# A change to a kernel

A Trainium2 kernel in Tile. Each change is traced through the code before it is run; then its result is given, and at the end why.

## The inputs

From the reference program:

~~~python
kernel_name = 'mk_macaron_d4_jaxref_r8_ad53f2'
~~~

The reference program's inputs, by name, type and shape:

~~~text
L0_attn_input_data: float32 [1, 2048, 128]
L0_attn_qk: float32 [128, 128]
L0_attn_ov: float32 [128, 128]
L0_ffn_W: float32 [128, 128]
L0_ffn_b: float32 [128]
L0_ffn_V_r: float32 [128, 32]
L0_ffn_C: float32 [128, 32]
L1_attn_a: float32 [32, 64]
L1_attn_b: float32 [32, 64]
L1_attn_c: float32 [32, 64]
L1_ffn_w12: float32 [8, 512, 128]
L1_ffn_w3: float32 [8, 128, 256]
L1_ffn_gate_w: float32 [8, 128]
L2_attn_Wq: float32 [128, 128]
L2_attn_bq: float32 [128]
L2_attn_Wk: float32 [128, 128]
L2_attn_bk: float32 [128]
L2_attn_Wv: float32 [128, 128]
L2_attn_bv: float32 [128]
L2_attn_Wo: float32 [128, 128]
L2_attn_bo: float32 [128]
L2_ffn_w_gate: int32 [384, 128]
L2_ffn_w_up: int32 [384, 128]
L2_ffn_w_down: int32 [128, 384]
L3_attn_Wq: float32 [128, 128]
L3_attn_bq: float32 [128]
L3_attn_Wk: float32 [128, 128]
L3_attn_bk: float32 [128]
L3_attn_Wv: float32 [128, 128]
L3_attn_bv: float32 [128]
L3_attn_Wo: float32 [128, 128]
L3_attn_bo: float32 [128]
L3_ffn_q_w: float32 [128, 128]
L3_ffn_k_w: float32 [128, 128]
L3_ffn_v_w: float32 [128, 128]
L3_ffn_out_w: float32 [128, 128]
L3_ffn_gate_w: float32 [128, 128]
L3_ffn_gate_b: float32 [128]
L3_ffn_scale_w: float32 [16, 8]
L3_ffn_n1_g: float32 [128]
L3_ffn_n1_b: float32 [128]
L3_ffn_n2_g: float32 [128]
L3_ffn_n2_b: float32 [128]
L3_ffn_moe_gate_w: float32 [128, 8]
L3_ffn_moe_gate_b: float32 [8]
L3_ffn_w1: float32 [8, 128, 256]
L3_ffn_b1: float32 [8, 256]
L3_ffn_ln_g: float32 [8, 256]
L3_ffn_ln_b: float32 [8, 256]
L3_ffn_w2: float32 [8, 256, 128]
L3_ffn_b2: float32 [8, 128]
L3_ffn_res_scale: float32 [8]
~~~

## The kernel

This version passes the check below. Parts that the changes do not touch are left out, as marked.

~~~python
import math
from contextlib import ExitStack
import numpy as np
import concourse.bass as bass
import concourse.tile as tile
from concourse import mybir
from concourse._compat import with_exitstack
from concourse.masks import make_identity
F32 = mybir.dt.float32
F32R = mybir.dt.float32r
I32 = mybir.dt.int32
U32 = mybir.dt.uint32
AF = mybir.ActivationFunctionType
ALU = mybir.AluOpType
AX = mybir.AxisListType
PSUM = bass.MemoryType.PSUM
DRAM = bass.MemoryType.DRAM
P = 128
S = 2048
D = 128
NT = S // P
CW = 512
NC = S // CW
TC = CW // P
E = 8
NH = 16
HD = 8
NG = 4
NEG = -1.0e30
NK = 32
KD = 64
NP = NK // 2
NK_SCAN = 4
XT = (S - 1) // P
WTN = 516
@with_exitstack
def tile_macaron(ctx: ExitStack, tc: tile.TileContext, a: dict, out: bass.AP):
# ... lines 38 to 45 left out
        src = a[name] if src is None else src
# ... lines 47 to 56 left out
    order = {"pinned": False, "mode": "free"}
    def pin(ins):
        if order["pinned"]:
# ... lines 60 to 65 stand in the diff
    make_identity(nc, ident)
    anti = const.tile([P, P], F32, name="anti")
# ... lines 68 to 87 left out
    nc.gpsimd.iota(iota_i, pattern=[[1, E]], base=0, channel_multiplier=0)
    iota = const.tile([P, E], F32, name="iota")
# ... lines 90 to 92 left out
    before = const.tile([P, P], F32, name="before")
# ... lines 94 to 99 left out
    nc.gpsimd.iota(iota_pi, pattern=[[1, P]], base=0, channel_multiplier=0)
    iota_p = const.tile([P, P], F32, name="iota_p")
    nc.vector.tensor_copy(iota_p, iota_pi)
    iota_x = iota_p[:, 0 : E + XT]
    token_i = const.tile([P, NT], I32, name="token_i")
    nc.gpsimd.iota(token_i, pattern=[[P, NT]], base=0, channel_multiplier=1)
# ... lines 106 to 108 left out
    nc.gpsimd.iota(pidx_i, pattern=[[0, 1]], base=0, channel_multiplier=1)
    pidx = const.tile([P, 1], F32, name="pidx")
    nc.vector.tensor_copy(pidx, pidx_i)
    nc.vector.tensor_single_scalar(pidx_i, pidx_i, E - 1, op=ALU.bitwise_and)
    pidx8 = const.tile([P, 1], F32, name="pidx8")
    nc.vector.tensor_copy(pidx8, pidx_i)
    kr_in = []
    for n in ("shift", "aT", "bT", "cT"):
        kr_in.append(const.tile(list(a[n].shape), F32, name=n))
        loads[len(kr_in) % 2].dma_start(out=kr_in[-1], in_=a[n])
    x = const.tile([P, NT, D], F32, name="x")
    for c in range(NC):
        loads[c % 2].dma_start(
            out=x[:, c * TC : (c + 1) * TC, :],
            in_=a["x"][c * CW : (c + 1) * CW, :].rearrange("(t p) d -> p t d", p=P),
# ... lines 124 to 159 stand in the diff
        return v[:, c * TC : (c + 1) * TC, :]
    def layernorm_chunk(src, dst, c):
        norm(tiles_of(src, c), tiles_of(dst, c))
    def layernorm(src, dst):
# ... lines 164 to 177 left out
    def bias_to_x(c, row):
        xs = x[:, c * TC : (c + 1) * TC, :]
# ... lines 180 to 186 stand in the diff
            for t in range(TC):
                i = c * TC + t
                mm(ps[:, t, :], lhsT[:, i * P : (i + 1) * P], weight)
            add_to_x(c, ps, scale)
    def top2(pool, logits):
        NT = logits.shape[1]
# ... lines 193 to 196 left out
        def wide(v):
            return v.unsqueeze(2).to_broadcast([P, NT, E])
        idx = iota.unsqueeze(1).to_broadcast([P, NT, E])
# ... lines 200 to 222 stand in the diff
            _, xnT = normed(psum)
            for c in range(NC):
                bias_to_x(c, w["l0_b"])
            project_to_x(psum, xnT, w["weff"], 0.5)
    def l0_weights(pool):
# ... lines 228 to 230 left out
        with tc.tile_pool(name="l0w_ps", bufs=1, space=PSUM) as psum:
# ... lines 232 to 237 left out
        scale = 1.0 / math.sqrt(D)
# ... lines 239 to 260 left out
                pr = sb.tile([P, S], F32, tag="pr", name="pr")
# ... lines 262 to 266 left out
                    sc = ps_s.tile([P, half], F32, tag="sc", name="sc")
# ... lines 268 to 297 left out
                po = ps_1.tile([P, D], F32, tag="po", name="po")
# ... lines 299 to 333 left out
            A = mats.tile([P, NP, KD], F32, tag="A", name="A")
# ... lines 335 to 369 left out
                    A2 = mats.tile([P, NP, KD], F32, tag="A", name="A")
# ... lines 371 to 452 left out
            sb1 = es.enter_context(tc.tile_pool(name="m1", bufs=1))
# ... lines 454 to 459 left out
            logits = sb1.tile([P, NT, E], F32, name="logits")
# ... lines 461 to 479 left out
                    po = psum.tile([P, TC, D], F32, tag="po", name="po")
# ... lines 481 to 499 left out
    def ring(name, tag="w", shape=(P, CW), bufs=10):
        return pools["ring"].tile(list(shape), F32, tag=tag, name=name, bufs=bufs)
    def wide_tile(name):
        return ring(name, "pr", (P, WTN), 11)
    def banks(name):
        return pools["sc"].tile([P, 2, CW], F32, tag="sc", name=name)
    def bank(name):
        if order["mode"] == "drain":
            return banks(name)[:, 0, :]
        return pools["tp"].tile([P, CW], F32, tag="tp", name=name)
    def out_bank(name):
# ... lines 511 to 517 stand in the diff
            evac(dst, src)
    def queue():
        turn["q"] += 1
        return nc.scalar if order["mode"] in ("free", "fill") and turn["q"] % 2 else nc.sync
    def chain(tasks):
        for task in tasks:
# ... lines 524 to 526 left out
        for task in tasks:
            for _ in task:
                pass
    def four(ps):
        return ps.rearrange("p (t d) -> p t d", d=D)
    def normed_chunk(c, xn, xnT):
        norm(tiles_of(x, c), xn, on_act=order["mode"] != "drain")
        yield 2
        ps = bank("xn_tp")
# ... lines 536 to 539 left out
    def l2_chunk(c, w):
        HB = 3
        xn = ring("xn_t", "xn_t", (P, TC, D), 2)
        xc = ring("xc")
        yield from normed_chunk(c, xn, xc)
        hid = []
        for hb in range(HB):
            ps = banks("gu")
            mm(ps[:, 0, :], w["l2_wgT"][:, hb * P : (hb + 1) * P], xc)
            mm(ps[:, 1, :], w["l2_wuT"][:, hb * P : (hb + 1) * P], xc)
            h = ring("hid")
            if order["mode"] == "free":
                nc.scalar.activation(h, ps[:, 0, :], AF.Silu, scale=1.0)
# ... lines 553 to 561 stand in the diff
        for t in range(TC):
            for hb in range(HB):
                mm(po[:, t * P : (t + 1) * P], hid[hb][:, t * P : (t + 1) * P], w["l2_wdT"][:, hb, :],
                   start=hb == 0, stop=hb == HB - 1)
        add_to_x(c, four(po), 0.5)
        yield 1
    class Heads:
        causal = False
# ... lines 570 to 575 stand in the diff
            yield from self.project(which, c, hi.bitcast(F32R), lo.bitcast(F32R))
            parts = (hi, lo, lo, hi) if which == "q" else (hi, lo)
            d = (dq if which == "q" else dk)[c]
            for n, part in enumerate(parts):
                queue().dma_start(out=d[:, n * HD : (n + 1) * HD, :], in_=part)
            if which == "q":
# ... lines 582 to 598 stand in the diff
            yield from self.send("k", c)
            if c == 0:
                yield from self.send("q", 0)
        def value(self, c):
# ... lines 603 to 607 left out
            dst = va_flat[:, c * TC : (c + 1) * TC, 0 : NH * (HD + 1)].rearrange(
                "p t (h r) -> p t h r", r=HD + 1
            )[:, :, :, 0:HD]
            self.put_values(dst, ps.rearrange("p (t h d) -> p t h d", t=TC, d=HD))
            self.valued.add(c)
            yield 1
        def query(self, c):
# ... lines 615 to 635 stand in the diff
            self.xnT[c] = ring("xnT", "xnT", (P, CW), 4)
            yield from normed_chunk(c, xn, self.xnT[c])
        def project(self, which, c, hi, lo):
            tables = list(self.tables(c))
            cols = self.wp[self.pre + "_bcol"]
            n = 0 if which == "q" else 2
            ps = banks("pj")
            for k, half in enumerate("AB"):
# ... lines 644 to 660 stand in the diff
        def finish(self, c, ctxT):
            ps = bank("proj")
            for t in range(TC):
                mm(ps[:, t * P : (t + 1) * P], ctxT[:, t * P : (t + 1) * P], self.wp[self.pre + "_o"])
            add_to_x(c, four(ps), 1.0)
            yield 1
    class GatedHeads(Heads):
# ... lines 668 to 672 left out
        def normed(self, c):
            self.rows[c] = ring("rows", "rows", (P, TC, D), 4)
            self.xnT[c] = ring("xnT", "xnT", (P, CW), 4)
            yield from normed_chunk(c, self.rows[c], self.xnT[c])
        def project(self, which, c, hi, lo):
# ... lines 678 to 684 stand in the diff
                yield 1
                ps = bank("sg_ps")
# ... lines 687 to 694 stand in the diff
        def put_values(self, dst, ps):
            put(dst, ps)
        def finish(self, c, ctxT):
            w = self.w
            ps = bank("g_ps")
# ... lines 700 to 725 stand in the diff
                nc.sync.dma_start(
                    out=qp[j * KD : j * KD + KR + 2, :, :].bitcast(F32),
# ... lines 728 to 761 stand in the diff
                transpose(
                    pt[:, t * P : (t + 1) * P], mt[:, t, :, :].rearrange("p s h -> p (s h)")
                )
            mT = small.tile([8, CW], F32R, tag="h_mT", name="h_mT")
            nc.scalar.copy(mT, pt)
            for s in range(4):
                r = (s % 2) * KD + KR
                nc.sync.dma_start(
                    out=qp[r : r + 2, s // 2, :].bitcast(F32), in_=mT[2 * s : 2 * s + 2, :].bitcast(F32)
                )
        outs = {}
        weighted = {}
        def weight(u, kb, p):
            qc, g = u
            qp, _ = queries[u]
            diag = causal and kb >= qc * TC
            off = (kb - qc * TC) * P if diag else 0
            tiles = []
            for j in range(2):
                sc = pools["tp"].tile([P, CW], F32, tag="tp", name="st")
                r = slice(j * KD, (j + 1) * KD)
                mm(sc[:, off:], kp[r, 2 * g + p, kb * P : (kb + 1) * P], qp[r, p, off:])
# ... lines 784 to 790 stand in the diff
                nc.scalar.activation(pr[:, off:CW], sc[:, off:], AF.Exp, scale=A.scale)
                weighted.setdefault((u, kb), []).append(pr)
        def accumulate(u, kb, part):
            qc, g = u
            nkb = (qc + 1) * TC if causal else NT
            off = (kb - qc * TC) * P if causal and kb >= qc * TC else 0
            lo, hi = max(off, part * CW // 2), (part + 1) * CW // 2
# ... lines 798 to 810 left out
        def close(u):
            qc, g = u
# ... lines 813 to 818 left out
            for t in range(TC):
# ... lines 820 to 827 stand in the diff
            if g == NG - 1:
                yield 1
                ctx_c = contexts.pop(qc)
# ... lines 831 to 833 left out
                ctxT = ring("ctxT")
                nc.scalar.copy(ctxT, ps)
# ... lines 836 to 851 stand in the diff
        last = None
# ... lines 853 to 875 stand in the diff
                if w:
                    weight(*w, p)
                if s:
                    score(*s, p)
# ... lines 880 to 906 stand in the diff
        A.current = False
        left = [task for _, task in sorted(waiting, key=lambda e: e[0])]
        for c in range(followed, NC):
            left += follow(c)
# ... lines 911 to 917 left out
    def bc(row, n):
        return row.unsqueeze(1).to_broadcast([P, n, row.shape[1]])
    def col(v, n=E):
        return v.unsqueeze(2).to_broadcast([P, v.shape[1], n])
    class Experts:
        F = 256
        FB = F // P
        NX = E + XT
# ... lines 926 to 928 left out
        def small_tile(self, shape, name, dtype=F32):
            return pools["x1"].tile(list(shape), dtype, tag=name, name=name)
        def begin(self):
            self.rank = self.small_tile([P, NT], "rank")
# ... lines 933 to 940 stand in the diff
            w, sb = self.w, pools["x2"]
            rank, chosen, oh, rw, count = self.rank, self.chosen, self.oh, self.rw, self.count
# ... lines 943 to 950 stand in the diff
            )
            ps = bank("xx_tp")
            for t in range(TC):
                transpose(ps[:, t * P : (t + 1) * P], xc[:, t, :])
            xT = ring("xT")
            put(xT, ps)
            yield 1
            pl = bank("pl")[:, 0 : TC * E].rearrange("p (t e) -> p t e", e=E)
# ... lines 959 to 999 stand in the diff
            first_wts = []
            for s in range(E):
                first_wts.append(wide_tile("wt"))
                nc.sync.dma_start(out=first_wts[s], in_=a["b3_wt"][s * P : (s + 1) * P, :])
            finish_all(carried)
            for c in range(NC):
                bias_to_x(c, w["b3_n2b"])
            F, FB, NX = self.F, self.FB, self.NX
            rank, chosen, oh, count = self.rank, self.chosen, self.oh, self.count
# ... lines 1009 to 1067 stand in the diff
            def turned(b):
                s0, n = groups[b]
                sel = ring("sel", "ctx_c", (P, TC, D), 2)[0 : 2 * E, :, :].bitcast(F32R)
# ... lines 1071 to 1093 left out
            def first_product(b):
                s0, n = groups[b]
                g = made[b]
                mv = sb.tile([P, TC, 2], F32, tag="mv", name="mv", bufs=2)
                ps = banks("ph")
                ph = [ps[:, k // 2, k % 2 * F : (k % 2 + 1) * F] for k in range(n)]
                for k in range(n):
# ... lines 1101 to 1113 stand in the diff
                s0, n = groups[b]
                g = made[b]
                g["hT"] = [ring("hT") for _ in range(FB)]
                pts = [bank("h_tp") for _ in range(FB)]
# ... lines 1118 to 1127 left out
            def second_product(b):
                s0, n = groups[b]
                g = made.pop(b)
                po = out_bank("po")
                for k in range(n):
                    out_k = po[:, k * P : (k + 1) * P]
                    mm(out_k, g["sel"][:, k, :], b_2, stop=False)
                    for fb in range(FB):
# ... lines 1136 to 1142 stand in the diff
                )
            order["pinned"] = True
            turned(0)
            first_product(0)
            for b in range(len(groups)):
# ... lines 1148 to 1151 left out
                if more:
# ... lines 1153 to 1175 stand in the diff
            return [chain([tail(NC - 1), *after(NC - 1)])]
    def l3_weights(pool):
# ... lines 1178 to 1185 left out
        with tc.tile_pool(name="b3bias", bufs=1) as tmp:
# ... lines 1187 to 1196 left out
    og = dram.tile([(E + XT) * P, D], F32, name="og")
    rest = dram.tile([KD, CW], F32, name="rest")
    dk = [dram.tile([NH, 2 * HD, CW], F32, name=f"dk{c}") for c in range(NC)]
# ... lines 1200 to 1209 left out
        kp = pool.tile([P, NH // 2, S], F32R, name="kp")
# ... lines 1211 to 1246 left out
    kp, va_flat, qps = head_buffers(heads)
    pools["ring"] = ctx.enter_context(tc.tile_pool(name="ring", bufs=1))
    pools["x1"] = ctx.enter_context(tc.tile_pool(name="x1", bufs=1))
    pools["x2"] = ctx.enter_context(tc.tile_pool(name="x2", bufs=1))
    pools["tp"] = ctx.enter_context(tc.tile_pool(name="tp_ps", bufs=3, space=PSUM))
    pools["sc"] = ctx.enter_context(tc.tile_pool(name="sc_ps", bufs=2, space=PSUM))
    pools["av"] = ctx.enter_context(tc.tile_pool(name="av_ps", bufs=1, space=PSUM))
# ... lines 1254 to 1258 left out
    rope2, rope3 = RopeHeads("l2", w2, False), RopeHeads("l3", w3, True)
    gated = [GatedHeads(w3) for _ in range(2)]
    experts = [Experts(w3, g) for g in gated]
# ... lines 1262 to 1271 stand in the diff
    w = np.asarray(w)
    return w.reshape(*w.shape[:-1], NH, HD)[..., order].reshape(w.shape)
# ... lines 1274 to 1283 left out
    same = list(range(HD))
# ... lines 1285 to 1311 left out
    for pre, nm, t, oa, ob in (
        ("l2", "L2_attn", False, same, swap), ("l3", "L3_attn", True, odd_a, odd_b),
    ):
# ... lines 1315 to 1340 left out
        ], axis=2).reshape(E * P, WTN),
# ... lines 1342 to 1357 left out
~~~

## The check

Each version is built for the chip and then run in the instruction-level simulator with its race detector on. The run must end, and the outputs must be finite and agree with the reference within bounds. A version can fail by a data race, a semaphore race, a deadlock, NaN or inf, wrong values, a read of memory that it has not written, or a refusal by the build. The simulator fills memory that was never written with NaN and refuses most reads of bytes that still belong to an earlier tile. Tile gives a tile its slot at its first write; tiles of one tag take their slots in the order in which the code first writes them, while other ready work may be reordered; a deadlock over slots is found when the kernel is built. The race detector takes semaphore waits and drains, with what follows from them, as order. Queue order serves between TensorE's matmuls and transposes, except in the row-tile case below; on another engine it does not order a compute instruction's write after an earlier compute instruction's read, whatever the distance. It also counts as data races, when nothing orders them, two engines on one PSUM bank and 32-partition quadrant, reads included; two matmuls from different row tiles of one tiling mode into one bank and quadrant; and two Pool instructions in which different Q7 cores both read or both write the same 16 partitions, the cores being counted from each operand's start partition. A wait on an engine's compute instruction covers its earlier compute instructions. Most reads of SBUF or PSUM bytes last written under another tensor's name are refused, padding included.

## Change 1, to the kernel above

~~~diff
--- before.py
+++ after.py
@@ -60,6 +60,16 @@
             tc.keep_in_program_order(ins)
     def mm(dst, lhsT, rhs, start=True, stop=True):
         pin(nc.tensor.matmul(dst, lhsT=lhsT, rhs=rhs, start=start, stop=stop))
+    class Ordered:
+        def __getattr__(self, name):
+            method = getattr(nc.vector, name)
+            def call(*args, **kw):
+                ins = method(*args, **kw)
+                if order["mode"] in ("core", "drain"):
+                    tc.keep_in_program_order(ins)
+                return ins
+            return call
+    vec = Ordered()
     def transpose(dst, src):
         pin(nc.tensor.transpose(dst, src, ident))
     ident = const.tile([P, P], F32, name="ident")
@@ -124,36 +134,36 @@
         )
     def inv_sqrt(pool, var, shape, tag):
         v = pool.tile(shape, F32, tag=tag + "_v", name=tag + "_v")
-        nc.vector.tensor_scalar_add(v, var, 1e-5)
+        vec.tensor_scalar_add(v, var, 1e-5)
         g = pool.tile(shape, I32, tag=tag + "_g", name=tag + "_g")
-        nc.vector.tensor_single_scalar(g, v.bitcast(I32), 1, op=ALU.logical_shift_right)
-        nc.vector.tensor_scalar(g, g, -1.0, float(0x5F3759DF), ALU.mult, ALU.add)
+        vec.tensor_single_scalar(g, v.bitcast(I32), 1, op=ALU.logical_shift_right)
+        vec.tensor_scalar(g, g, -1.0, float(0x5F3759DF), ALU.mult, ALU.add)
         r = pool.tile(shape, F32, tag=tag + "_r", name=tag + "_r")
         prev = g.bitcast(F32)
         for _ in range(3):
             h = pool.tile(shape, F32, tag=tag + "_h", name=tag + "_h")
-            nc.vector.tensor_tensor(h, prev, prev, ALU.mult)
-            nc.vector.scalar_tensor_tensor(h, h, -0.5, v, ALU.mult, ALU.mult)
-            nc.vector.scalar_tensor_tensor(r, h, 1.5, prev, ALU.add, ALU.mult)
+            vec.tensor_tensor(h, prev, prev, ALU.mult)
+            vec.scalar_tensor_tensor(h, h, -0.5, v, ALU.mult, ALU.mult)
+            vec.scalar_tensor_tensor(r, h, 1.5, prev, ALU.add, ALU.mult)
             prev = r
         return r
     def norm(src, dst, on_act=False):
         stats = small.tile([P, TC, 6], F32, tag="ln_stats", name="ln_stats")
         mv = small.tile([P, TC, 2], F32, tag="ln_mv", name="ln_mv")
         for t in range(TC):
-            nc.vector.bn_stats(stats[:, t, :], src[:, t, :])
-            nc.vector.bn_aggr(mv[:, t, :], stats[:, t, :])
+            vec.bn_stats(stats[:, t, :], src[:, t, :])
+            vec.bn_aggr(mv[:, t, :], stats[:, t, :])
         rstd = inv_sqrt(small, mv[:, :, 1], [P, TC], "ln")
         if on_act:
             nb = small.tile([P, TC], F32, tag="ln_nb", name="ln_nb")
-            nc.vector.scalar_tensor_tensor(nb, mv[:, :, 0], -1.0, rstd, ALU.mult, ALU.mult)
+            vec.scalar_tensor_tensor(nb, mv[:, :, 0], -1.0, rstd, ALU.mult, ALU.mult)
         for t in range(TC):
             if on_act:
                 nc.scalar.activation(
                     dst[:, t, :], src[:, t, :], AF.Identity, bias=nb[:, t : t + 1], scale=rstd[:, t : t + 1]
                 )
             else:
-                nc.vector.tensor_scalar(
+                vec.tensor_scalar(
                     dst[:, t, :], src[:, t, :], mv[:, t, 0:1], rstd[:, t : t + 1], ALU.subtract, ALU.mult
                 )
     def tiles_of(v, c):
@@ -180,7 +190,7 @@
         nc.gpsimd.tensor_tensor(xs, xs, row.unsqueeze(1).to_broadcast([P, TC, D]), ALU.add)
     def add_to_x(c, ps, scale):
         xs = x[:, c * TC : (c + 1) * TC, :]
-        nc.vector.scalar_tensor_tensor(xs, ps, scale, xs, ALU.mult, ALU.add)
+        vec.scalar_tensor_tensor(xs, ps, scale, xs, ALU.mult, ALU.add)
     def project_to_x(psum, lhsT, weight, scale):
         for c in range(NC):
             ps = psum.tile([P, TC, D], F32, tag="tp", name="proj")
@@ -200,23 +210,23 @@
         idx8 = iota8.unsqueeze(1).to_broadcast([P, NT, E])
         def first_max(values, n):
             m, i, oh, w = t2("m" + n), t2("i" + n), t3("oh" + n), t3("w")
-            nc.vector.tensor_reduce(m, values, AX.X, ALU.max)
-            nc.vector.tensor_tensor(w, values, wide(m), ALU.is_equal)
-            nc.vector.scalar_tensor_tensor(w, w, -float(E), idx8, ALU.mult, ALU.add)
-            nc.vector.tensor_reduce(i, w, AX.X, ALU.min)
-            nc.vector.tensor_tensor(oh, wide(i), idx, ALU.is_equal)
+            vec.tensor_reduce(m, values, AX.X, ALU.max)
+            vec.tensor_tensor(w, values, wide(m), ALU.is_equal)
+            vec.scalar_tensor_tensor(w, w, -float(E), idx8, ALU.mult, ALU.add)
+            vec.tensor_reduce(i, w, AX.X, ALU.min)
+            vec.tensor_tensor(oh, wide(i), idx, ALU.is_equal)
             return m, i, oh
         m1, i1, oh1 = first_max(logits, "1")
         rest = t3("rest")
-        nc.vector.scalar_tensor_tensor(rest, oh1, NEG, logits, ALU.mult, ALU.add)
+        vec.scalar_tensor_tensor(rest, oh1, NEG, logits, ALU.mult, ALU.add)
         m2, i2, oh2 = first_max(rest, "2")
         e, den = t2("e"), t2("den")
-        nc.vector.tensor_tensor(e, m2, m1, ALU.subtract)
+        vec.tensor_tensor(e, m2, m1, ALU.subtract)
         nc.scalar.activation(e, e, AF.Exp)
-        nc.vector.tensor_scalar_add(den, e, 1.0)
+        vec.tensor_scalar_add(den, e, 1.0)
         p1, p2 = t2("p1"), t2("p2")
-        nc.vector.reciprocal(p1, den)
-        nc.vector.tensor_tensor(p2, e, p1, ALU.mult)
+        vec.reciprocal(p1, den)
+        vec.tensor_tensor(p2, e, p1, ALU.mult)
         return (p1, i1, oh1), (p2, i2, oh2)
     def l0_ffn(w):
         with tc.tile_pool(name="l0f_ps", bufs=2, space=PSUM) as psum:
@@ -511,7 +521,7 @@
         return pools["av"].tile([P, CW], F32, tag="av", name=name)
     def put(dst, src):
         if order["mode"] == "drain":
-            nc.vector.tensor_copy(dst, src)
+            vec.tensor_copy(dst, src)
         elif order["mode"] == "fill":
             nc.scalar.copy(dst, src)
         else:
@@ -553,9 +563,9 @@
                 scale = 1.0
             else:
                 nc.scalar.activation(h, ps[:, 0, :], AF.Tanh, scale=0.5)
-                nc.vector.scalar_tensor_tensor(h, h, 1.0, ps[:, 0, :], ALU.add, ALU.mult)
+                vec.scalar_tensor_tensor(h, h, 1.0, ps[:, 0, :], ALU.add, ALU.mult)
                 scale = 0.5
-            nc.vector.scalar_tensor_tensor(h, h, scale, ps[:, 1, :], ALU.mult, ALU.mult)
+            vec.scalar_tensor_tensor(h, h, scale, ps[:, 1, :], ALU.mult, ALU.mult)
             hid.append(h)
             yield 1
         po = bank("po")
@@ -570,6 +580,18 @@
         scale = 1.0 / math.sqrt(HD)
         def __init__(self):
             self.current = False
+            self.queries = {}
+            self.units = [(qc, g) for qc in range(NC) for g in range(NG)]
+            self.scores, self.weights = [], []
+            for u in self.units:
+                nk = u[0] + 1 if self.causal else NC
+                nkb = (u[0] + 1) * TC if self.causal else NT
+                if u == self.units[0]:
+                    self.scores += [(self, u, t, kc) for kc in range(nk) for t in range(TC)]
+                else:
+                    self.scores += [(self, u, t, kc) for t in range(TC) for kc in range(nk)]
+                self.weights += [(u, kb) for kb in range(nkb)]
+            self.scored = 0
             self.waiting_keys, self.loaded, self.sent, self.valued, self.ready = [], set(), set(), set(), set()
         def send(self, which, c):
             hi, lo = ring("hi"), ring("lo")
@@ -582,17 +604,24 @@
                 self.sent.add(c)
             elif self.current:
                 self.load_keys(c)
+            elif order["mode"] == "drain":
+                self.load_keys(c, (0,))
+                self.waiting_keys.append((c, (1,)))
             else:
-                self.waiting_keys.append(c)
+                self.waiting_keys.append((c, (0, 1)))
             yield 1
-        def load_keys(self, c):
-            for j in range(2):
-                for n in range(2):
-                    r = j * KD + n * 2 * HD
-                    nc.sync.dma_start(
-                        out=kp[r : r + 2 * HD, :, c * CW : (c + 1) * CW].bitcast(F32), in_=rows_of(dk[c], j)
-                    )
-            self.loaded.add(c)
+        def load_keys(self, c, halves=(0, 1)):
+            for h in halves:
+                ps = slice(4 * h, 4 * h + 4)
+                for j in range(2):
+                    for n in range(2):
+                        r = j * KD + n * 2 * HD
+                        nc.sync.dma_start(
+                            out=kp[r : r + 2 * HD, ps, c * CW : (c + 1) * CW].bitcast(F32),
+                            in_=rows_of(dk[c], j)[:, ps, :],
+                        )
+            if 0 in halves:
+                self.loaded.add(c)
         def prepare(self, c):
             yield from self.normed(c)
             self.ready.add(c)
@@ -615,21 +644,22 @@
             yield from self.send("q", c)
     def round_hi(hi, full):
         if order["mode"] == "drain":
-            nc.vector.tensor_copy(hi, full)
+            vec.tensor_copy(hi, full)
         else:
             nc.scalar.copy(hi, full)
     def rows_of(d, j):
         return d.rearrange("(p j) r w -> j r p w", j=2)[j]
     class RopeHeads(Heads):
         def __init__(self, pre, wp, causal):
+            self.pre, self.wp, self.causal = pre, wp, causal
             super().__init__()
-            self.pre, self.wp, self.causal = pre, wp, causal
             self.v_weight = wp[pre + "_v"]
             self.xnT = {}
         def tables(self, c):
             for name in ("cos", "sin"):
                 t = ring(name)
-                nc.gpsimd.dma_start(out=t, in_=a[f"{self.pre}_{name}"][:, c * CW : (c + 1) * CW])
+                where = nc.sync if order["mode"] == "free" else nc.gpsimd
+                where.dma_start(out=t, in_=a[f"{self.pre}_{name}"][:, c * CW : (c + 1) * CW])
                 yield t
         def normed(self, c):
             xn = ring("xn_t", "xn_t", (P, TC, D), 2)
@@ -644,17 +674,17 @@
                 mm(ps[:, k, :], self.wp[f"{self.pre}_{which}{half}"], self.xnT[c])
             turned = [ring("rot") for _ in range(2)]
             for k in range(2):
-                nc.vector.scalar_tensor_tensor(
+                vec.scalar_tensor_tensor(
                     turned[k], ps[:, k, :], cols[:, n + k : n + k + 1], tables[k], ALU.add, ALU.mult
                 )
-            engine = nc.vector if order["mode"] == "drain" else nc.gpsimd
+            engine = vec if order["mode"] == "drain" else nc.gpsimd
             engine.tensor_tensor(turned[0], turned[0], turned[1], ALU.add)
             round_hi(hi, turned[0])
             engine.tensor_tensor(lo, turned[0], hi.bitcast(F32), ALU.subtract)
             yield 1
         def put_values(self, dst, ps):
             bv = self.wp[self.pre + "_bv"].rearrange("p (h d) -> p h d", d=HD)
-            nc.vector.tensor_tensor(dst, ps, bv.unsqueeze(1).to_broadcast([P, TC, NH, HD]), ALU.add)
+            vec.tensor_tensor(dst, ps, bv.unsqueeze(1).to_broadcast([P, TC, NH, HD]), ALU.add)
         def value(self, c):
             yield from super().value(c)
             bias_to_x(c, self.wp[self.pre + "_bo"])
@@ -678,7 +708,7 @@
             ps = bank(which + "_ps")
             mm(ps, self.w["b3_" + which], self.xnT[c])
             full = ps
-            engine = nc.vector
+            engine = vec
             if which == "q":
                 full = ring("full")
                 put(full, ps)
@@ -687,8 +717,8 @@
                 mm(ps, self.w["b3_sw"], full)
                 sg = ring("sg")
                 nc.scalar.activation(sg, ps, AF.Tanh, scale=0.5)
-                engine = nc.vector if order["mode"] == "drain" else nc.gpsimd
-                nc.vector.scalar_tensor_tensor(full, sg, 1.0, full, ALU.add, ALU.mult)
+                engine = vec if order["mode"] == "drain" else nc.gpsimd
+                vec.scalar_tensor_tensor(full, sg, 1.0, full, ALU.add, ALU.mult)
             round_hi(hi, full)
             engine.tensor_tensor(lo, full, hi.bitcast(F32), ALU.subtract)
             yield 1
@@ -700,26 +730,25 @@
             mm(ps, w["b3_g"], ctxT)
             sg = ring("sg")
             nc.scalar.activation(sg, ps, AF.Tanh, bias=w["b3_gb"], scale=0.5)
-            nc.vector.tensor_scalar(sg, sg, 0.5, 0.5, ALU.mult, ALU.add)
-            nc.vector.tensor_tensor(sg, sg, ctxT, ALU.mult)
+            vec.tensor_scalar(sg, sg, 0.5, 0.5, ALU.mult, ALU.add)
+            vec.tensor_tensor(sg, sg, ctxT, ALU.mult)
             yield 1
             ps = bank("o_ps")
             for t in range(TC):
                 mm(ps[:, t * P : (t + 1) * P], sg[:, t * P : (t + 1) * P], w["b3_o"])
-            nc.vector.tensor_tensor(self.rows[c], self.rows[c], four(ps), ALU.add)
+            vec.tensor_tensor(self.rows[c], self.rows[c], four(ps), ALU.add)
             yield 1
-    def attend(A, carried, follow):
+    def attend(A, carried, follow, after=None):
         causal = A.causal
         KR = 4 * HD
         HV = HD + 1
         A.current = True
-        for c in A.waiting_keys:
-            A.load_keys(c)
-        units = [(qc, g) for qc in range(NC) for g in range(NG)]
-        queries = {}
-        def begin(u):
+        for c, halves in A.waiting_keys:
+            A.load_keys(c, halves)
+        units, queries, weights = A.units, A.queries, A.weights
+        def begin(B, u):
             qc, g = u
-            assert qc in A.sent
+            assert qc in B.sent
             qp = qps[turn["qp"] % len(qps)]
             turn["qp"] += 1
             for j in range(2):
@@ -728,34 +757,36 @@
                     in_=rows_of(dq[qc], j)[:, 2 * g : 2 * g + 2, :],
                 )
             mx = small.tile([P, TC, 4, NC], F32, tag="h_mx", name="h_mx")
-            queries[u] = qp, mx
-        def score(u, t, kc, p):
+            B.queries[u] = qp, mx
+        def score(B, u, t, kc, p):
             qc, g = u
-            qp, mx = queries[u]
-            diag = causal and kc == qc
+            qp, mx = B.queries[u]
+            diag = B.causal and kc == qc
             wd = (t + 1) * P if diag else CW
             sc = banks("sn")
             for j in range(2):
                 r = slice(j * KD, (j + 1) * KD)
-                mm(sc[:, j, :wd], qp[r, p, t * P : (t + 1) * P],
-                   kp[r, 2 * g + p, kc * CW : kc * CW + wd])
+                pin(nc.tensor.matmul(
+                    sc[:, j, :wd], lhsT=qp[r, p, t * P : (t + 1) * P],
+                    rhs=kp[r, 2 * g + p, kc * CW : kc * CW + wd], start=True, stop=True,
+                ))
             if diag:
-                nc.vector.tensor_tensor(
+                vec.tensor_tensor(
                     sc[:, :, wd - P : wd], sc[:, :, wd - P : wd],
                     mask_qk.unsqueeze(1).to_broadcast([P, 2, P]), ALU.add,
                 )
-            nc.vector.tensor_reduce(mx[:, t, 2 * p : 2 * p + 2, kc], sc[:, :, :wd], AX.X, ALU.max)
+            vec.tensor_reduce(mx[:, t, 2 * p : 2 * p + 2, kc], sc[:, :, :wd], AX.X, ALU.max)
         def maxima(u):
             qc, g = u
             qp, mx = queries[u]
             nk = qc + 1 if causal else NC
             m = small.tile([P, TC, 4], F32, tag="h_m", name="h_m")
-            nc.vector.tensor_reduce(m, mx[:, :, :, :nk], AX.X, ALU.max, negate=True)
+            vec.tensor_reduce(m, mx[:, :, :, :nk], AX.X, ALU.max, negate=True)
             mr = small.tile([P, TC, 4], F32R, tag="h_mr", name="h_mr")
-            nc.vector.tensor_copy(mr, m)
+            vec.tensor_copy(mr, m)
             mt = small.tile([P, TC, 4, 2], F32, tag="h_mt", name="h_mt")
-            nc.vector.tensor_copy(mt[:, :, :, 0], mr.bitcast(F32))
-            nc.vector.tensor_tensor(mt[:, :, :, 1], m, mr.bitcast(F32), ALU.subtract)
+            vec.tensor_copy(mt[:, :, :, 0], mr.bitcast(F32))
+            vec.tensor_tensor(mt[:, :, :, 1], m, mr.bitcast(F32), ALU.subtract)
             yield 1
             pt = bank("mt_ps")[0:8, :]
             for t in range(TC):
@@ -784,7 +815,7 @@
                 tiles.append(sc)
             for sc in tiles:
                 if diag:
-                    nc.vector.tensor_tensor(
+                    vec.tensor_tensor(
                         sc[:, off : off + P], sc[:, off : off + P], mask_kq, ALU.add
                     )
                 pr = wide_tile("pr")
@@ -820,8 +851,8 @@
                 transpose(pt[:, t * P : (t + 1) * P], ot[:, t * P : (t + 1) * P])
             pt4 = pt.rearrange("p (t s r) -> p t s r", t=TC, r=32)
             rd = small.tile([P, TC, 4], F32, tag="h_rd", name="h_rd")
-            nc.vector.reciprocal(rd, pt4[:, :, :, HD])
-            nc.vector.tensor_tensor(
+            vec.reciprocal(rd, pt4[:, :, :, HD])
+            vec.tensor_tensor(
                 contexts[qc][:, :, g * 32 : (g + 1) * 32].rearrange("p t (s d) -> p t s d", d=HD),
                 pt4[:, :, :, 0:HD], rd.unsqueeze(3).to_broadcast([P, TC, 4, HD]), ALU.mult,
             )
@@ -836,16 +867,8 @@
                 yield 1
                 yield from A.finish(qc, ctxT)
                 finished.add(qc)
-        begin(units[0])
-        scores, weights = [], []
-        for u in units:
-            nk = u[0] + 1 if causal else NC
-            nkb = (u[0] + 1) * TC if causal else NT
-            if u == units[0]:
-                scores += [(u, t, kc) for kc in range(nk) for t in range(TC)]
-            else:
-                scores += [(u, t, kc) for t in range(TC) for kc in range(nk)]
-            weights += [(u, kb) for kb in range(nkb)]
+        if units[0] not in queries:
+            begin(A, units[0])
         LAG = 4
         waiting = []
         ready = {}
@@ -853,23 +876,32 @@
         own = chain([A.value(c) for c in range(NC)] + [A.query(c) for c in range(1, NC)])
         beside = [[0, task] for task in (*carried, own)]
         followed = 0
-        order["pinned"] = True
-        n = ns = nw = 0
+        n = nw = 0
         while nw < len(weights) or last:
-            s = scores[ns] if ns < len(scores) else None
+            order["pinned"] = True
+            B = A if A.scored < len(A.scores) else after
+            s = B.scores[B.scored] if B and B.scored < len(B.scores) else None
             w = weights[nw] if nw < len(weights) else None
-            order["mode"] = "drain" if s is None else "core" if nw else "fill"
+            order["mode"] = "drain" if B is not A else "core" if nw else "fill"
             if w and (ready.get(w[0], n + 1) > n or w[1] // TC not in A.valued):
                 w = None
-            if s and units.index(s[0]) > units.index(weights[nw][0]) + 2:
+            if B is A:
+                if s and units.index(s[1]) > units.index(weights[nw][0]) + 2:
+                    s = None
+            elif s and s[1] != units[0]:
                 s = None
-            if s and s[2] not in A.loaded:
+            if s and s[3] not in B.loaded:
                 s = None
-            k = units.index(s[0]) + 1 if s and s[1:] == (0, 0) else len(units)
-            if k < len(units) and units[k][0] not in A.sent:
+            if s and B is not A and units[0] not in B.queries:
+                if 0 in B.sent:
+                    begin(B, units[0])
+                else:
+                    s = None
+            if s and s[1] not in B.queries:
                 s = None
-            elif k < len(units):
-                begin(units[k])
+            k = units.index(s[1]) + 1 if s and B is A else len(units)
+            if k < len(units) and units[k] not in queries and units[k][0] in A.sent:
+                begin(A, units[k])
             due = [e for e in waiting if e[0] <= n]
             waiting[:] = [e for e in waiting if e[0] > n]
             for p in range(2):
@@ -880,27 +912,29 @@
                 if last and accumulate(*last, p):
                     due.insert(0, (n, close(last[0])))
             for _, task in due:
-                after = next(task, None)
-                if after is not None:
-                    waiting.append((n + after, task))
+                later = next(task, None)
+                if later is not None:
+                    waiting.append((n + later, task))
             if order["mode"] == "drain":
                 while followed in finished:
                     beside.append([n, chain(follow(followed))])
                     followed += 1
+            order["pinned"] = order["mode"] != "fill"
             for entry in beside[:2]:
                 if entry[0] <= n:
-                    after = next(entry[1], None)
-                    if after is None:
+                    later = next(entry[1], None)
+                    if later is None:
                         beside.remove(entry)
                     else:
-                        entry[0] = n + after
+                        entry[0] = n + later
             last = w
             nw += w is not None
-            ns += s is not None
-            if s and (ns == len(scores) or scores[ns][0] != s[0]):
-                task = maxima(s[0])
-                waiting.append((n + next(task), task))
-                ready[s[0]] = n + LAG
+            if s:
+                B.scored += 1
+                if B is A and (A.scored == len(A.scores) or A.scores[A.scored][1] != s[1]):
+                    task = maxima(s[1])
+                    waiting.append((n + next(task), task))
+                    ready[s[1]] = n + LAG
             n += 1
         order["pinned"] = False
         order["mode"] = "free"
@@ -933,8 +967,9 @@
             self.chosen = self.small_tile([P, NT], "chosen")
             self.oh = self.small_tile([P, NT, E], "oh")
             self.rw = self.small_tile([P, NT], "rw")
+            self.wsum = self.small_tile([P, NT], "wsum")
             self.count = self.small_tile([P, NT + 1, E], "count")
-            nc.vector.memset(self.count[:, 0, :], 0.0)
+            vec.memset(self.count[:, 0, :], 0.0)
         def route(self, c):
             if c == 0:
                 self.begin()
@@ -943,8 +978,8 @@
             ts_ = slice(c * TC, (c + 1) * TC)
             xc = self.heads.rows[c]
             norm(xc, xc, on_act=order["mode"] != "drain")
-            nc.vector.tensor_tensor(xc, xc, bc(w["b3_n1g"], TC), ALU.mult)
-            nc.vector.tensor_tensor(xc, xc, bc(w["b3_n1b"], TC), ALU.add)
+            vec.tensor_tensor(xc, xc, bc(w["b3_n1g"], TC), ALU.mult)
+            vec.tensor_tensor(xc, xc, bc(w["b3_n1b"], TC), ALU.add)
             yield 3
             nc.sync.dma_start(
                 out=xg[c * CW : (c + 1) * CW, :].rearrange("(t p) d -> p t d", p=P), in_=xc
@@ -959,41 +994,41 @@
             for t in range(TC):
                 mm(pl[:, t, :], xT[:, t * P : (t + 1) * P], w["b3_mg"])
             logits = sb.tile([P, TC, E], F32, tag="logits", name="logits")
-            nc.vector.tensor_tensor(logits, pl, bc(w["b3_mgb"], TC), ALU.add)
+            vec.tensor_tensor(logits, pl, bc(w["b3_mgb"], TC), ALU.add)
             (p1, i1, _), (p2, i2, _) = top2(sb, logits)
-            wsum = sb.tile([P, TC], F32, tag="wsum", name="wsum")
-            nc.vector.tensor_tensor(wsum, p1, p2, ALU.add)
-            nc.vector.tensor_tensor(chosen[:, ts_], i1, i2, ALU.max)
-            nc.vector.tensor_tensor(oh[:, ts_, :], col(chosen[:, ts_]), bc(iota, TC), ALU.is_equal)
+            wsum = self.wsum[:, ts_]
+            vec.tensor_tensor(wsum, p1, p2, ALU.add)
+            vec.tensor_tensor(chosen[:, ts_], i1, i2, ALU.max)
+            vec.tensor_tensor(oh[:, ts_, :], col(chosen[:, ts_]), bc(iota, TC), ALU.is_equal)
             yield 3
             pr = bank("rank_ps")[:, 0 : 2 * TC * E].rearrange("p (k t e) -> p k t e", k=2, e=E)
             mm(pr[:, 0, :, :], before, oh[:, ts_, :])
             mm(pr[:, 1, :, :], ones, oh[:, ts_, :])
             for t in range(TC):
                 i = c * TC + t
-                nc.vector.tensor_tensor(count[:, i + 1, :], pr[:, 1, t, :], count[:, i, :], ALU.add)
+                vec.tensor_tensor(count[:, i + 1, :], pr[:, 1, t, :], count[:, i, :], ALU.add)
             r3 = sb.tile([P, TC, E], F32, tag="r3", name="r3")
-            nc.vector.tensor_tensor(r3, pr[:, 0, :, :], count[:, ts_, :], ALU.add)
-            nc.vector.tensor_tensor(r3, r3, oh[:, ts_, :], ALU.mult)
-            nc.vector.tensor_reduce(rank[:, ts_], r3, AX.X, ALU.add)
+            vec.tensor_tensor(r3, pr[:, 0, :, :], count[:, ts_, :], ALU.add)
+            vec.tensor_tensor(r3, r3, oh[:, ts_, :], ALU.mult)
+            vec.tensor_reduce(rank[:, ts_], r3, AX.X, ALU.add)
             rank_i = sb.tile([P, TC], I32, tag="rank_i", name="rank_i")
-            nc.vector.tensor_copy(rank_i, rank[:, ts_])
-            nc.vector.tensor_single_scalar(rank_i, rank_i, P - 1, op=ALU.bitwise_and)
+            vec.tensor_copy(rank_i, rank[:, ts_])
+            vec.tensor_single_scalar(rank_i, rank_i, P - 1, op=ALU.bitwise_and)
             column = sb.tile([P, TC], F32, tag="column", name="column")
-            nc.vector.tensor_copy(column, rank_i)
+            vec.tensor_copy(column, rank_i)
             self.place[c] = ring("place", "xnT", (P, CW), 4)
             for t in range(TC):
                 i = c * TC + t
-                nc.vector.tensor_scalar(
+                vec.tensor_scalar(
                     self.place[c][:, t * P : (t + 1) * P], iota_p, column[:, t : t + 1], token[:, i : i + 1],
                     ALU.is_equal, ALU.mult,
                 )
             r3 = sb.tile([P, TC, E], F32, tag="r3", name="r3")
-            nc.vector.tensor_tensor(r3, oh[:, ts_, :], bc(w["b3_rs"], TC), ALU.mult)
-            nc.vector.tensor_reduce(rw[:, ts_], r3, AX.X, ALU.add)
-            nc.vector.tensor_tensor(rw[:, ts_], rw[:, ts_], wsum, ALU.mult)
-            nc.vector.tensor_scalar_add(wsum, wsum, 1.0)
-            nc.vector.tensor_tensor(xc, xc, col(wsum, D), ALU.mult)
+            vec.tensor_tensor(r3, oh[:, ts_, :], bc(w["b3_rs"], TC), ALU.mult)
+            vec.tensor_reduce(rw[:, ts_], r3, AX.X, ALU.add)
+            vec.tensor_tensor(rw[:, ts_], rw[:, ts_], wsum, ALU.mult)
+            vec.tensor_scalar_add(wsum, wsum, 1.0)
+            vec.tensor_tensor(xc, xc, col(wsum, D), ALU.mult)
             yield 1
         def run(self, carried, after):
             w = self.w
@@ -1009,59 +1044,59 @@
             small_tile = self.small_tile
             sb = pools["x2"]
             sel_1 = small_tile([2 * E, NX], "sel_1")
-            nc.vector.tensor_scalar(sel_1[:, :E], iota[0 : 2 * E, :], pidx8[0 : 2 * E, :], None, ALU.is_equal)
+            vec.tensor_scalar(sel_1[:, :E], iota[0 : 2 * E, :], pidx8[0 : 2 * E, :], None, ALU.is_equal)
             n_i = small_tile([P, E], "n_i", I32)
-            nc.vector.tensor_scalar(n_i, count[:, NT, :], 1.0, -1.0, ALU.max, ALU.add)
-            nc.vector.tensor_single_scalar(n_i, n_i, 7, op=ALU.logical_shift_right)
+            vec.tensor_scalar(n_i, count[:, NT, :], 1.0, -1.0, ALU.max, ALU.add)
+            vec.tensor_single_scalar(n_i, n_i, 7, op=ALU.logical_shift_right)
             extra = small_tile([P, E], "extra")
-            nc.vector.tensor_copy(extra, n_i)
+            vec.tensor_copy(extra, n_i)
             ends = [small_tile([P, 4 + E], f"ends{k}") for k in range(2)]
             for k in range(2):
-                nc.vector.memset(ends[k][:, 0:4], 0.0)
-            nc.vector.tensor_copy(ends[0][:, 4:], extra)
+                vec.memset(ends[k][:, 0:4], 0.0)
+            vec.tensor_copy(ends[0][:, 4:], extra)
             for k, sh in enumerate((1, 2, 4)):
-                nc.vector.tensor_tensor(
+                vec.tensor_tensor(
                     ends[(k + 1) % 2][:, 4:], ends[k % 2][:, 4:], ends[k % 2][:, 4 - sh : 4 + E - sh], ALU.add
                 )
             end = ends[1][:, 4:]
             first = small_tile([P, E], "first")
-            nc.vector.tensor_tensor(first, end, extra, ALU.subtract)
+            vec.tensor_tensor(first, end, extra, ALU.subtract)
             jump = small_tile([P, E], "jump")
-            nc.vector.tensor_scalar(jump, first, float(P), float(E * P - P), ALU.mult, ALU.add)
-            nc.vector.scalar_tensor_tensor(jump, iota, -float(P), jump, ALU.mult, ALU.add)
+            vec.tensor_scalar(jump, first, float(P), float(E * P - P), ALU.mult, ALU.add)
+            vec.scalar_tensor_tensor(jump, iota, -float(P), jump, ALU.mult, ALU.add)
             j3 = small_tile([P, NT, E], "j3")
-            nc.vector.tensor_tensor(j3, oh, bc(jump, NT), ALU.mult)
+            vec.tensor_tensor(j3, oh, bc(jump, NT), ALU.mult)
             slot = small_tile([P, NT], "slot")
-            nc.vector.tensor_reduce(slot, j3, AX.X, ALU.add)
+            vec.tensor_reduce(slot, j3, AX.X, ALU.add)
             far = small_tile([P, NT], "far")
-            nc.vector.tensor_scalar(far, rank, float(P), None, ALU.is_ge)
-            nc.vector.tensor_tensor(slot, slot, far, ALU.mult)
-            nc.vector.tensor_tensor(slot, slot, rank, ALU.add)
-            nc.vector.scalar_tensor_tensor(slot, chosen, float(P), slot, ALU.mult, ALU.add)
+            vec.tensor_scalar(far, rank, float(P), None, ALU.is_ge)
+            vec.tensor_tensor(slot, slot, far, ALU.mult)
+            vec.tensor_tensor(slot, slot, rank, ALU.add)
+            vec.scalar_tensor_tensor(slot, chosen, float(P), slot, ALU.mult, ALU.add)
             slot_i = small_tile([P, NT], "slot_i", I32)
-            nc.vector.tensor_copy(slot_i, slot)
+            vec.tensor_copy(slot_i, slot)
             tile_i = small_tile([P, NT], "tile_i", I32)
-            nc.vector.tensor_single_scalar(tile_i, slot_i, 7, op=ALU.logical_shift_right)
+            vec.tensor_single_scalar(tile_i, slot_i, 7, op=ALU.logical_shift_right)
             tile_f = small_tile([P, NT], "tile_f")
-            nc.vector.tensor_copy(tile_f, tile_i)
+            vec.tensor_copy(tile_f, tile_i)
             in_tile = small_tile([P, NT, NX], "in_tile")
-            nc.vector.tensor_tensor(in_tile, col(tile_f, NX), bc(iota_x, NT), ALU.is_equal)
+            vec.tensor_tensor(in_tile, col(tile_f, NX), bc(iota_x, NT), ALU.is_equal)
             ps = out_bank("who_ps")[:, 0:NX]
             for i in range(NT):
                 mm(ps, self.place[i // TC][:, i % TC * P : (i % TC + 1) * P], in_tile[:, i, :],
                    start=i == 0, stop=i == NT - 1)
             who = small_tile([P, NX], "who", U32)
-            nc.vector.tensor_copy(who, ps)
+            vec.tensor_copy(who, ps)
             g3 = small_tile([P, XT, E], "g3")
-            nc.vector.tensor_tensor(g3, col(iota_x[:, 0:XT]), bc(end, XT), ALU.is_ge)
+            vec.tensor_tensor(g3, col(iota_x[:, 0:XT]), bc(end, XT), ALU.is_ge)
             te = small_tile([P, XT], "te")
-            nc.vector.tensor_reduce(te, g3, AX.X, ALU.add)
-            nc.vector.tensor_scalar_min(te, te, float(E - 1))
+            vec.tensor_reduce(te, g3, AX.X, ALU.add)
+            vec.tensor_scalar_min(te, te, float(E - 1))
             w_row = small_tile([P, XT], "w_row")
-            nc.vector.tensor_scalar(w_row, te, float(P), pidx, ALU.mult, ALU.add)
+            vec.tensor_scalar(w_row, te, float(P), pidx, ALU.mult, ALU.add)
             w_row_i = small_tile([P, XT], "w_row_i", U32)
-            nc.vector.tensor_copy(w_row_i, w_row)
-            nc.vector.tensor_scalar(sel_1[:, E:], te[0 : 2 * E, :], pidx8[0 : 2 * E, :], None, ALU.is_equal)
+            vec.tensor_copy(w_row_i, w_row)
+            vec.tensor_scalar(sel_1[:, E:], te[0 : 2 * E, :], pidx8[0 : 2 * E, :], None, ALU.is_equal)
             b_1, b_2 = w["b3_b1s"], w["b3_b2s"]
             groups = [(s0, min(TC, NX - s0)) for s0 in range(0, NX, TC)]
             made = {}
@@ -1101,13 +1136,13 @@
                     mm(ph[k], g["sel"][:, k, :], b_1, stop=False)
                     mm(ph[k], g["gT"][:, k * P : (k + 1) * P], g["wts"][k][:, 0:F], start=False)
                     st = sb.tile([P, 6], F32, tag="st", name="st", bufs=2)
-                    nc.vector.bn_stats(st, ph[k])
-                    nc.vector.bn_aggr(mv[:, k, :], st)
+                    vec.bn_stats(st, ph[k])
+                    vec.bn_aggr(mv[:, k, :], st)
                 rs = inv_sqrt(sb, mv[:, :n, 1], [P, n], "rs")
                 pair = [ring("hn") for _ in range(2)]
                 g["hn"] = [pair[k // 2][:, k % 2 * F : (k % 2 + 1) * F] for k in range(n)]
                 for k in range(n):
-                    nc.vector.tensor_scalar(
+                    vec.tensor_scalar(
                         g["hn"][k], ph[k], mv[:, k, 0:1], rs[:, k : k + 1], ALU.subtract, ALU.mult
                     )
             def turned_back(b):
@@ -1136,7 +1171,7 @@
                         mm(out_k, g["hT"][fb][:, k * P : (k + 1) * P],
                            g["wts"][k][:, F + fb * D : F + (fb + 1) * D], start=False, stop=fb == FB - 1)
                 og_s = ring("og_s")
-                nc.vector.tensor_copy(og_s[:, : n * P], po[:, : n * P])
+                vec.tensor_copy(og_s[:, : n * P], po[:, : n * P])
                 nc.sync.dma_start(
                     out=og[s0 * P : (s0 + n) * P, :].rearrange("(k p) d -> p k d", p=P),
                     in_=four(og_s)[:, :n, :],
@@ -1153,23 +1188,26 @@
                     first_product(b + 1)
                 second_product(b)
             order["pinned"] = False
+            results = []
+            for c in range(NC):
+                results.append(four(wide_tile("yg")[:, 0:CW]))
+                for t in range(TC):
+                    i = c * TC + t
+                    nc.gpsimd.indirect_dma_start(
+                        results[c][:, t, :], None, og[:, :],
+                        bass.IndirectOffsetOnAxis(ap=slot_i[:, i : i + 1], axis=0),
+                    )
             def tail(c):
-                yg = four(ring("yg"))
+                yg = results[c]
                 y = self.heads.rows[c]
                 for t in range(TC):
                     i = c * TC + t
-                    nc.gpsimd.indirect_dma_start(
-                        yg[:, t, :], None, og[:, :],
-                        bass.IndirectOffsetOnAxis(ap=slot_i[:, i : i + 1], axis=0),
-                    )
-                for t in range(TC):
-                    i = c * TC + t
-                    nc.vector.scalar_tensor_tensor(
+                    vec.scalar_tensor_tensor(
                         y[:, t, :], yg[:, t, :], self.rw[:, i : i + 1], y[:, t, :], ALU.mult, ALU.add
                     )
                 norm(y, y, on_act=True)
-                nc.vector.tensor_tensor(y, y, bc(w["b3_n2g"], TC), ALU.mult)
-                nc.vector.tensor_tensor(tiles_of(x, c), tiles_of(x, c), y, ALU.add)
+                vec.tensor_tensor(y, y, bc(w["b3_n2g"], TC), ALU.mult)
+                vec.tensor_tensor(tiles_of(x, c), tiles_of(x, c), y, ALU.add)
                 yield 2
             for c in range(NC - 1):
                 finish_all([tail(c), *after(c)])
@@ -1262,10 +1300,10 @@
     for c in range(NC - 1):
         finish_all([l2_chunk(c, w2), rope2.prepare(c)])
     carried = [chain([l2_chunk(NC - 1, w2), rope2.prepare(NC - 1)])]
-    carried = attend(rope2, carried, lambda c: [l2_chunk(c, w2), gated[0].prepare(c)])
+    carried = attend(rope2, carried, lambda c: [l2_chunk(c, w2), gated[0].prepare(c)], gated[0])
     carried = attend(gated[0], carried, lambda c: [experts[0].route(c)])
     carried = experts[0].run(carried, lambda c: [rope3.prepare(c)])
-    carried = attend(rope3, carried, lambda c: [gated[1].prepare(c)])
+    carried = attend(rope3, carried, lambda c: [gated[1].prepare(c)], gated[1])
     carried = attend(gated[1], carried, lambda c: [experts[1].route(c)])
     finish_all(experts[1].run(carried, lambda c: [store(c)]))
 def _ordered(w, order):
~~~

### Trace

1. Hunks in diff order.
 - `Ordered`/`vec` wraps `nc.vector` and calls `tc.keep_in_program_order(ins)` in modes core and drain. Most `nc.vector.` calls become `vec.`.
 - `Heads.__init__` now holds `queries`, `units`, `scores`, `weights`, `scored`. `RopeHeads` sets `causal` before `super().__init__()`.
 - `send`/`load_keys` split `kp` into pair halves 0:4 and 4:8.
 - `tables` uses the sync queue in free mode.
 - `attend` takes `after`; `begin` and `score` take the head object `B`; the pinned flag changes around the `beside` tasks.
 - `wsum` moves to pool x1 as [P, NT].
 - `run` gathers all four result chunks early into `wide_tile("yg")`, tag "pr", 11 slots.
 - The calls pass `gated[0]` and `gated[1]` as `after`.

2. `Ordered`: can a forced vector order form a cycle over slots? Take the earliest unissued instruction in code order. Its data inputs, and its pinned predecessors, stand earlier in the code. Tiles of one tag get slots in code order, so every slot holder is an earlier tile. A cycle therefore needs a tag with more live tiles in code order than slots. The vec hunks add no tile; the tags below are looked at next.

3. The `beside` pinning, `order["pinned"] = order["mode"] != "fill"`, only loosens fill, since previously every `mm` and `transpose` in the loop was pinned. The score matmuls stay pinned through `pin(nc.tensor.matmul(...))`. By step 2's argument, loosening adds no cycle.

4. Constructor order: `Heads.__init__` reads `self.causal`. `RopeHeads` assigns it first; `GatedHeads` has the class attribute `causal = False` unless its left-out lines say otherwise. Score tuples are `(self, u, t, kc)`, so `s[1]` is the unit, `s[3]` the key chunk, and `score(*s, p)` matches `score(B, u, t, kc, p)`.

5. `load_keys` shapes: `rows_of(dk[c], j)` is [16, 8, 512]; `[:, ps, :]` gives [16, 4, 512]. The destination `kp[r : r + 16, ps, 512 columns]` is [16, 4, 512]. Partitions come from dim 0 on the SBUF side. These are legal.

6. Does loading half 0 for the next head in drain overwrite keys the current head still reads? `weight` reads `kp[r, 2 * g + p, ...]`, so half 0 serves g = 0 and 1, half 1 serves g = 2 and 3. Drain starts when unit 15, (3,3), is fully scored. Unit 15 may begin only when `weights[nw]` is at unit 13 or later.
 - Scores per unit are TC*nk, and weights are (qc+1)*TC or NT: 16 and 16 for the last units of either kind.
 - With weights at the first block of unit 13 when unit 15 starts, both advance one per trip, and 16 trips later weights stand at unit 14 (g = 2).
 - A weight stall there would need `ready[unit 13]` in the future, but unit 13 was scored at least 16 trips earlier and LAG is 4. All chunks are valued by then.
 So weights traced in drain read only pairs 4 to 7. Half 1 goes to `waiting_keys` as `(c, (1,))` and is loaded at the next `attend`, after the loop that reads it.

7. Are `dk`, `dq` intact for the delayed half? The half 1 loads are the first statements of the next `attend`; no key send by another head stands between. `dq[0]` is rewritten by the next head's query 0 in drain, when the current head's qc = 0 units were long begun.

8. Next head's first unit in drain: `elif s and s[1] != units[0]` limits it to unit (0,0), pairs 0 and 1, which are in half 0. `s[3] not in B.loaded` holds until the chunk is loaded, and `begin(B, units[0])` waits for `0 in B.sent`. The buffers in flight are units 14, 15 and the new one, no more than the earlier peak of one weighted, two scored ahead and one begun.

9. Maxima run only for `B is A`. Could unit (0,0) be completely scored as `after`, so that `ready` never appears and the loop spins? For non-causal gated heads unit 0 needs kc = 0..3, 16 scores. Chunk 3 comes from `follow(3)`, which needs 3 in `finished`, added by the last close after a `yield`. The loop ends in the trip in which that close first runs. So at most 12 scores are taken early, and the last 4 run in the next `attend`. This rests on `causal` being False.

10. `begin` of the next unit: old code stalled at the first score if the query was unsent; new code retries on each score of the unit, yet if none succeeds `s` becomes None and nothing begins it. Is that reachable? The tightest case is rope3 (causal), units of 4 scores.
 - Unit (0,0) scores at trips 0..3, `ready` is 7, weights run 7..10. Unit index 3 needs weights at index 1, so trips 12..15.
 - `own` runs values 0..2 at trips 0, 2 and 4; value(3) plausibly comes with chunk 3, near trip 6 after `tail` (yield 2) and `normed_chunk` (yield 2). Query 1 is sent near trips 7 to 10.
 A margin of several trips remains; exact yields in left-out lines are not known. For non-causal heads unit 3 starts only after all of unit 0's weights, hence all values, and lasts 16 trips. Closed on the count.

11. PSUM tag "sc" has two slots. In drain both scores and `bank()` use it. The visible segments (project, l2 `po`, maxima) empty the bank before the next yield, so at most one or two tiles live. The row tiles j = 0 and 1 write `sc[:, 0]` and `sc[:, 1]`, which are different banks.

12. `wsum`: written as `p1 + p2` on its slice, used for `rw`, then incremented, then read. Same order, own slice per chunk. Growth is small.

13. `yg`: four "pr" tiles, after the last `second_product` ended the weights' use. Three are read inside `run`; the fourth by `tail(NC - 1)` at trip 0 of the next `attend`, before the first weight takes a "pr" tile near trip 7. The gather follows all `og` writes in code, and Tile orders it by semaphore. The Trainium skill says a DMA reading an earlier DMA's output needs that completion wait; Tile supplies it for the tracked DRAM tile. All 128x4 columns of each yg chunk are gathered before use.

14. `tables` on the sync queue is a plain F32 copy, which the Trainium skill allows for hardware descriptor generation.

15. Weighing: the riskiest access is half 0 of `kp` loaded while the old head still weights; the `+ 2` limit with equal score and weight counts closes it. The `begin` retry is second, closed by the trip count. No certain fault was found, so the forecast is that the check is met.

Verdict before the run: it passes the check (chance of passing: 78 in 100).

### Result

The version passed the check. It also gave the right result on a Trainium2 chip.

## Why change 1 passed

A near version deadlocked:

~~~text
DeadlockException: Deadlock detected!
Tile ends0_41638 (needed by I-41640, InstMemset from kernel.py::67) is waiting for a slot of tag 'ends0' (without tag= or offset=, a tile's tag is its name) of pool 'x1' (bufs=1); all of that tag's slots are held by ends0_24786.
Tile ends1_41639 (needed by I-41641, InstMemset from kernel.py::67) is waiting for a slot of tag 'ends1' (without tag= or offset=, a tile's tag is its name) of pool 'x1' (bufs=1); all of that tag's slots are held by ends1_24787.
[cut]
~~~

From that version to this one:

~~~diff
--- before.py
+++ after.py
@@ -968,4 +968,5 @@
             self.oh = self.small_tile([P, NT, E], "oh")
             self.rw = self.small_tile([P, NT], "rw")
+            self.wsum = self.small_tile([P, NT], "wsum")
             self.count = self.small_tile([P, NT + 1, E], "count")
             vec.memset(self.count[:, 0, :], 0.0)
@@ -996,5 +997,5 @@
             vec.tensor_tensor(logits, pl, bc(w["b3_mgb"], TC), ALU.add)
             (p1, i1, _), (p2, i2, _) = top2(sb, logits)
-            wsum = sb.tile([P, TC], F32, tag="wsum", name="wsum")
+            wsum = self.wsum[:, ts_]
             vec.tensor_tensor(wsum, p1, p2, ALU.add)
             vec.tensor_tensor(chosen[:, ts_], i1, i2, ALU.max)
~~~

The easiest place to break was the routing of two chunks at once. In drain, `for entry in beside[:2]` steps two `route` tasks together. Each writes `wsum`, passes `yield 3`, and reads it afterwards in `rw` and `col(wsum, D)`. In code order, chunk 1's `wsum` is therefore written before chunk 0's is last read.

The near version took it from `sb.tile(..., tag="wsum")` in pool `x2`, opened with `bufs=1`. The later write needs the slot that the earlier chunk's reads release, while `tc.keep_in_program_order(ins)` now puts those reads behind that write: a cycle. Here `self.wsum[:, ts_]` is a slice of one [P, NT] tile, so no second slot is wanted. Before the change the same tag passed because Vector instructions were not pinned.

The printed part of the message names only `ends0` and `ends1`. Both are probably symptoms: the first layer's unpinned memsets took the slots, their later readers hang on `count` from the stuck routing, and the second layer's memsets then wait. The rest is cut, so the `wsum` cycle rests on the code and on the diff, whose only changes are the lines that make and use `wsum`. The rule, slots given in code order with Vector order forced, comes from the code and the stated Tile behaviour.

The trace in hindsight. The forecast was right. Step 2 stated the deciding condition, "a tag with more live tiles in code order than slots", but step 12 closed `wsum` with "own slice per chunk" and "Growth is small" and never counted the alternative: two live tiles on one slot, under pinned Vector order. The line that mattered was passed over, and step 15 named the halves of `kp` instead. Steps 9 and 10 rest partly on left-out lines (the gated class body, the yields of `value` and `normed_chunk`). The pass settles the doubt over the `begin` retry and over the score banks for this build.

To carry over. When a change forces program order on an engine, list each tile of a one-slot tag that this engine writes and reads and that lives across a `yield` while two such tasks are interleaved: the tag's next tile must not be first written before the last read of this one in code.
